# A change to a kernel

A Trainium2 kernel in raw Bass for eight cores. Each change is traced through the code before it is run; then its result is given, and at the end why.

## The inputs

From the reference program:

~~~python
kernel_name = 'mk_vit_tower_d1_tok_img2048_r4_9c4b92'
~~~

The reference program's inputs, by name, type and shape, before any split over the cores:

~~~text
x: float32 [16, 192, 64, 2]
L0_tok_log_dt: float32 [192]
L0_tok_B_ri: float32 [192, 64, 2]
L0_tok_inv_A_real: float32 [192, 64]
L0_tok_A_imag: float32 [192, 64]
L0_attn_qk_w: float32 [512, 512]
L0_attn_vg_w: float32 [1024, 512]
L0_attn_o_w: float32 [512, 512]
L0_attn_a_w: float32 [16, 512]
L0_attn_b_w: float32 [16, 512]
L0_attn_b_bias: float32 [16]
L0_attn_beta_bias: float32 [16]
L0_attn_A_log: float32 [16]
L0_attn_dt_bias: float32 [16]
L0_attn_q_conv_w: float32 [256, 1, 4]
L0_attn_k_conv_w: float32 [256, 1, 4]
L0_attn_v_conv_w: float32 [512, 1, 4]
L0_ffn_gate_up_packed: int32 [2816, 64]
L0_ffn_gate_up_scales: float16 [4, 2816]
L0_ffn_down_packed: int32 [512, 176]
L0_ffn_down_scales: float16 [11, 512]
~~~

## The kernel

This version passes the check below. Parts that the changes do not touch are left out, as marked.

~~~python
import math
from contextlib import ExitStack
import concourse.bass as bass
from concourse import mybir
F32 = mybir.dt.float32
F16 = mybir.dt.float16
F8 = mybir.dt.float8e4
I32 = mybir.dt.int32
ALU = mybir.AluOpType
ACT = mybir.ActivationFunctionType
X = mybir.AxisListType.X
CORES = 8
P = 128
B = 2
T = 192
C = 512
N = 64
H, DK, DV = 16, 16, 32
TC = P // B
NCH = T // TC
SUB = 16
NS = TC // SUB
HH, H8 = 2, 8
U = B * HH
KC = C // P
TAPS = 4
HIST = TAPS - 1
NM = 8
# ... lines 29 to 32 left out
NA, NB = 16, 32
HT = T // 2
TP = 16
PC = TC // (2 * TP)
# ... lines 37 to 39 left out
FROM_PSUM, ROOM_IN_PSUM = 4, 5
SAMPLES = U * NS
PAIR, COLS = 2 * SUB, 3 * 2 * SUB
# ... lines 43 to 49 left out
EPS_LN, EPS_L2, EPS_O, EPS_Y = 1e-5, 1e-6, float(2.0 ** -23), 1e-6
PZ = 2 * SUB + 4
FP8_SCALE = 64.0
# ... lines 53 to 63 left out
IN_BANK_6 = OUT_BANK.count(6)
RSQRT_FIRST = -(2.0 ** (-13 / 27))
RSQRT_BITS = 0x5EF9DF25 - (1 << 31)
# ... lines 67 to 73 stand in the diff
UNPACK_AFTER = {2: 0, 3: 1, 6: 5, 7: 6, 4: 3}
UP_HALF = UPW // 2
EARLY = (NS - 1) * H8
SPAN = EARLY + NS * H8
PAIRS = [(m, min(2, KF - m)) for m in range(0, KF, 2)]
def program(nc, ins, out):
    ctx = ExitStack()
    def sb(name, shape, dt=F32):
        return ctx.enter_context(nc.sbuf_tensor(name, shape, dt))
    def sem(name):
        return ctx.enter_context(nc.semaphore(name))
# ... lines 85 to 91 stand in the diff
        by_row = by_row.rearrange("p (z n) -> p z n", z=4)
        lower = lower.rearrange("p (k i j) -> p k i j", k=2, j=SUB)
        taps = taps.rearrange("p (m q) -> p m q", q=TAPS)
        shift = sb("shift", [P, 2], I32)
        decay_rate = sb("decay_rate", [P, 1])
# ... lines 97 to 107 left out
        htok, xn, xT = sb("htok", [P, NCH, C]), sb("xn", [P, C]), sb("xT", [P, KC, P])
        hsb, sq = sb("hsb", [P, C]), xn
# ... lines 110 to 112 left out
        gate = sb("gate", [P, KC, P])
        arena = sb("arena", [P, SAMPLES * COLS + SAMPLES * 2 * PAIR])
        tpk = arena[:, 0:SAMPLES * COLS].rearrange("p (n x) -> p n x", x=COLS)
        kksb = arena[:, SAMPLES * COLS:].rearrange("p (n x) -> p n x", x=2 * PAIR)
# ... lines 117 to 120 left out
        kkp, zp = sb("kkp", [P, SUB, PAIR]), sb("zp", [P, 4, SUB])
        inv, inv_t = sb("inv", [P, 2, SUB]), sb("inv_t", [P, 2, SUB])
        mask_q = sb("mask_q", [P, SUB, SUB])
        gw = sb("gw", [P, 12, SUB])
        gp = sb("gp", [P, 2, 2 * SUB])
# ... lines 126 to 128 left out
        zsb = am[0:2 * H, 0:P]
# ... lines 130 to 147 left out
                code_, scale_ = own[:, k * C:(k + 1) * C], own[:, 2 * C + k * C // 2:2 * C + (k + 1) * C // 2]
                nib = own[:, 3 * C:4 * C]
            return code_.bitcast(I32), scale_.bitcast(F16), nib.bitcast(I32), width
# ... lines 151 to 157 stand in the diff
        def sems(prefix, names):
            return [sem(prefix + n) for n in names.split()]
        const_in, weights_in, exp_in, set_in, x_in, dve_set, sin_in, sin_out = sems("", "const_in weights_in exp_in set_in x_in dve_set sin_in sin_out")
        code_in = [sem("code_in%d" % q) for q in range(len(TILES))]
        unpacked, dve_decoded, pool_decoded = (sem(n) for n in ("unpacked", "dve_decoded", "pool_decoded"))
# ... lines 163 to 171 stand in the diff
        o_sq, o_on, o_g, o_att, o_res = sems("o_", "sq on g att res")
        f_xn, f_xTp, f_xT, f_gu, f_sg, f_hid, f_y, f_sy, f_res, f_out = sems("f_", "xn xTp xT gu sg hid y sy res out")
        dve_done, pool_done, act_done = sem("dve_done"), sem("pool_done"), sem("act_done")
        N_CONST = 2
        def sp_order(made, fetch, load, evacuate, pairwise, invert, samplewise, down):
            load(0)
            load(5)
            load(1)
            made(0)
            fetch(0)
            load(6)
# ... lines 183 to 209 stand in the diff
            codes(0)
            rights(2)
            normalise(0)
            codes(5)
            rights(3)
# ... lines 215 to 221 stand in the diff
            normalise(1)
            masks(0)
            take(0, 1)
            invert(0)
            flip(0)
# ... lines 227 to 230 left out
            renew(0, 0)
            resid(0, 1)
            codes(7)
            renew(0, 1)
            resid(0, 2)
# ... lines 236 to 242 stand in the diff
            growth(1)
            attend(0)
            take(1, 1)
            spans(1)
            codes(3)
# ... lines 248 to 257 left out
            resid(1, 0)
            hidden(0, 5)
            codes(4)
            renew(1, 0)
            resid(1, 1)
# ... lines 263 to 269 stand in the diff
            resid(1, 3)
            renew(1, 3)
            output(1)
            gated(1)
            spans(2)
# ... lines 275 to 305 left out
        def pool_order(lefts, codes):
# ... lines 307 to 312 left out
            codes(1)
            codes(6)
            codes(2)
            lefts(5)
# ... lines 317 to 329 stand in the diff
            take(0, 0)
            gates(0)
            half(3)
            act_qk(0)
            sums(0)
# ... lines 335 to 344 stand in the diff
            half(4)
            opened(0)
            turn(1)
            solve(0)
            start(0, 0)
            start(0, 1)
            take(1, 0)
# ... lines 352 to 363 stand in the diff
            evacuate(1, 1)
            rotate(0)
            spans(1)
            sums(1)
# ... lines 368 to 379 left out
            take(2, 0)
            gates(2)
# ... lines 382 to 389 stand in the diff
            down(0)
            evacuate(2, 1)
            spans(2)
            sums(2)
# ... lines 394 to 510 left out
        def counted(order, names):
            before, passed = {}, dict.fromkeys(names, 0)
            def noting(name):
                def piece(*at_):
                    before[(name, *at_)] = dict(passed)
                    passed[name] += 1
# ... lines 517 to 525 stand in the diff
            if q < UP_PIECES:
                sides = lambda a: a.rearrange("p (a n) -> p a n", a=2)
                return [(sides(wgu[:, k, :])[:, :, q * UP_HALF:(q + 1) * UP_HALF], sides(value[:, k:4 * UPW:4]), sides(scale)) for k in range(KC)]
# ... lines 529 to 532 left out
        def decoded_before(engine, q):
            passed = DECODE[:DECODE.index(q) + 1]
            engine.wait_ge(dve_decoded, sum(DVE_TILES[p] for p in passed))
            engine.wait_ge(pool_decoded, sum(POOL_TILES[p] for p in passed))
# ... lines 537 to 543 left out
        def diagonals_read(engine, q):
            if q == 3:
# ... lines 546 to 555 stand in the diff
            if m < 4:
                return cv[:, m, :].rearrange("p (b t) -> p b t", b=B), lambda a: a
            there = by_sample(cv[:, 4:8, :].rearrange("p m r -> p (m r)"))[:, (m - 4) // 2, (m - 4) % 2]
            return there.rearrange("p (b s) i -> p b s i", b=B), lambda a: a.rearrange("p b (s i) -> p b s i", i=SUB)
# ... lines 560 to 564 left out
        def _(sp):
            sp.dma_start(exps, ins["exps"]).then_inc(exp_in, 16)
            sp.dma_start(xri, ins["x"]).then_inc(x_in, 16)
            sp.dma_start(consts[:], ins["consts"]).then_inc(const_in, 16)
            sp.dma_start(shift[:], ins["shift"]).then_inc(const_in, 16)
            for dst, name in ((wqkv, "wqkv"), (wg, "wg"), (wo, "wo")):
                sp.dma_start(dst[:], ins[name].rearrange("(k p) n -> p k n", p=P)).then_inc(weights_in, 16)
            sp.dma_start(wab[:], ins["wab"].rearrange("(k p) n -> p k n", p=P)).then_inc(weights_in, 16)
            def load_codes(q):
                k = q % 2
                words_, scale, _, _ = cut(q)
                if q in FREED_BY:
                    decoded_before(sp, FREED_BY[q])
                if q < UP_PIECES:
                    cols = slice(q * UPW, (q + 1) * UPW)
                    for half in range(2):
                        sp.dma_start(words_[half * N:(half + 1) * N], ins["gup"][:, cols]).then_inc(code_in[q], 16)
                        for g in range(KC):
                            at_ = half * N + g * 16
                            sp.dma_start(scale[at_:at_ + 16], ins["gus"][g:g + 1, cols].to_broadcast([16, UPW])).then_inc(code_in[q], 16)
                elif q == UP_PIECES:
                    sp.wait_ge(a_h, NCH * PC)
                    sp.dma_start(words_[:, 0:C], ins["dnp"][0:P, :]).then_inc(code_in[q], 16)
                    for g in range(8):
                        sp.dma_start(scale[g * 16:g * 16 + 16, 0:C], ins["dns"][g:g + 1, :].to_broadcast([16, C])).then_inc(code_in[q], 16)
                else:
                    y = q - UP_PIECES - 1
                    rest = ins["dnp"][P + 16 * y:P + 16 * y + 16, :]
                    sp.dma_start(words_[:, 0:C], rest.unsqueeze(1).to_broadcast([16, 8, C])).then_inc(code_in[q], 16)
                    sp.dma_start(scale[:, 0:C], ins["dns"][8 + y:9 + y, :].to_broadcast([P, C])).then_inc(code_in[q], 16)
# ... lines 595 to 615 stand in the diff
            def samplewise(c):
                sp.wait_ge(p_out, 16 * (c + 1))
                if c >= 2:
                    sp.wait_ge(r_o, NS * (c - 1))
                src = pzd[c].rearrange("(n h) i x -> (h i) n x", h=H8)
                sp.dma_start(pzh[:, c % 2], src).then_inc(p_in, 16)
            def down(c):
                sp.wait_ge(f_res, c + 1)
# ... lines 624 to 631 stand in the diff
        def _(dve):
            count = [0]
            def go(i):
                count[0] += 1
                i.then_inc(dve_done, 1)
            def settle():
                dve.wait_ge(dve_done, count[0])
            def step(i):
                go(i)
                settle()
# ... lines 642 to 767 left out
            dve.tensor_tensor(first[:, 0], x1[:, 0], x2[:, 0], ALU.subtract).then_inc(a_first, 1)
            dve.scalar_tensor_tensor(first[:, 1], x1[:, 1], -1.0, x2[:, 1], ALU.mult, ALU.subtract).then_inc(a_first, 1)
# ... lines 770 to 776 stand in the diff
                right = rights_[:, i % 2]
                if i >= 2:
                    dve.wait_ge(a_h, i - 1)
                dve.wait_ge(a_neg, 1)
                table, spare = right_powers if i < FROM_PSUM else powers, room if i < ROOM_IN_PSUM else ee
# ... lines 782 to 793 left out
            def lefts(i):
# ... lines 795 to 809 left out
            def codes(q):
# ... lines 811 to 852 left out
            def triangle(a, size):
                each = a.rearrange("p (g x) -> p g x", x=17 * 2 * size)
# ... lines 855 to 861 stand in the diff
                    dve.wait_ge(b_tap, NM * (c - 1) + 4 * half + 4)
                ms = range(4 * half, 4 * half + 4)
                for q in range(1, TAPS if c else 0):
                    for m in ms:
                        there, like = conv_rows(m)
                        i = dve.scalar_tensor_tensor(there, like(cb[:, m, :, q:q + TC]), taps[:, m, q:q + 1], there, ALU.mult, ALU.add)
                        i.then_inc(b_conv, 1) if half == 0 and (q, m) == (TAPS - 1, ms[-1]) else go(i)
# ... lines 869 to 873 left out
                    mixed = cv[:, 4:8, :].rearrange("p m r -> p (m r)") if c else ps[:, 4, :]
                    dve.transpose(vt[:].rearrange("p n v -> p (n v)"), mixed).then_inc(b_vadd, 1)
# ... lines 876 to 895 stand in the diff
                for n in range(4):
                    a, b = gp[:, n % 2], gp[:, (n + 1) % 2]
                    step(dve.tensor_tensor(b[:, SUB:], a[:, SUB:], a[:, SUB - 2 ** n:2 * SUB - 2 ** n], ALU.add))
                total = gp[:, 0, SUB:]
                step(dve.tensor_tensor(dec[:], total.unsqueeze(1).to_broadcast(full), total.unsqueeze(2).to_broadcast(full), ALU.subtract))
                dve.tensor_scalar(dec[:], dec[:], 0.0, None, ALU.min).then_inc(p_dif, 1)
            def masks(c):
# ... lines 903 to 913 left out
                step(dve.tensor_tensor(dec[:], dec[:], lower[:, 0].rearrange("p i j -> p j i"), ALU.mult))
                dve.tensor_tensor(dec[:], dec[:], gw[:, 10, :].unsqueeze(1).to_broadcast(full), ALU.mult).then_inc(p_mask, 1)
            def flip(c):
# ... lines 917 to 923 stand in the diff
                step(dve.tensor_copy(tm[:, 16:256:34], am[:, 16:256:34]))
                (ta, tb, to), (_, _, ao) = triangle(tm[:], 2), triangle(am[:], 2)
                by_a, by_b = (a[:, :, 1:2, 0].to_broadcast([P, 4, 2]) for a in (ta, tb))
                turn = xm[:, 0:8].rearrange("p (g i) -> p g i", i=2)
# ... lines 928 to 952 left out
            def unit_parts(c, s):
                here = slice(s, SAMPLES, NS)
                grown = [pzh[:, c % 2, here, 2 * SUB + x:2 * SUB + x + 1].to_broadcast([P, U, DV]) for x in (1, 2, 3)]
                return (here, lambda a: a.rearrange("p (u v) -> p u v", u=U), *grown)
            def resid(c, s):
                n = NS * c + s
                here, by_unit, grown_k, _, decay = unit_parts(c, s)
# ... lines 960 to 963 left out
                dve.tensor_tensor(rr[:], carry[:, 0], vsb[:, c % 2, here, :], ALU.subtract).then_inc(r_r, 1)
                dve.wait_ge(r_s, n)
                step(dve.tensor_tensor(carry[:, 1], state[:], decay, ALU.mult))
            def renew(c, s):
                n = NS * c + s
                here, by_unit, _, grown_q, _ = unit_parts(c, s)
                dve.wait_ge(r_zk, n + 1)
                dve.tensor_tensor(state[:], carry[:, 1], by_unit(ps[:, 3, 0:P]), ALU.subtract).then_inc(r_s, 1)
                step(dve.tensor_tensor(carry[:, 2], by_unit(ps[:, 3, P:2 * P]), grown_q, ALU.mult))
                dve.wait_ge(o_on, c)
                dve.tensor_tensor(osb[:, here, :], carry[:, 2], by_unit(ps[:, 3, 2 * P:3 * P]), ALU.subtract).then_inc(r_o, 1)
            def output(c):
                total, root, spare = norms[:, 0], norms[:, 1], norms[:, 2]
                dve.wait_ge(o_sq, c + 1)
# ... lines 978 to 984 stand in the diff
                    rsqrt(root, total, spare)
                step(dve.tensor_tensor(osb[:], osb[:], root.unsqueeze(2).to_broadcast([P, SAMPLES, DV]), ALU.mult))
                dve.transpose(yy[:], osb[:].rearrange("p n v -> p (n v)")).then_inc(o_on, 1)
            def gated(c):
                dve.wait_ge(o_on, c + 1)
                dve.wait_ge(b_gate, c + 1)
# ... lines 991 to 993 left out
                for g in range(HH):
                    there, opened = (a[:, 2 * g:2 * g + 2, :].rearrange("p h (n i) -> p h n i", i=SUB) for a in (of, gate))
                    i = dve.tensor_tensor(there, by_sample(yy[:])[:, g], opened, ALU.mult)
                i.then_inc(o_g, 1)
            def attend(c):
                dve.wait_ge(o_att, c + 1)
                dve.tensor_tensor(htok[:, c, :], htok[:, c, :], ps[:, OUT_BANK[c], :], ALU.add).then_inc(o_res, 1)
# ... lines 1001 to 1008 left out
            def down(c):
                st = stat[:, c, 1]
                dve.wait_ge(f_sy, c + 1)
                if ("down", c) not in ROOT_ON_ACT:
# ... lines 1013 to 1019 stand in the diff
            def go(i):
                count[0] += 1
                i.then_inc(pool_done, 1)
            def settle():
                pool.wait_ge(pool_done, count[0])
            def step(i):
                go(i)
                settle()
            def lefts(i):
# ... lines 1029 to 1052 left out
            def codes(q):
# ... lines 1054 to 1061 left out
        def _(act):
# ... lines 1063 to 1065 left out
            def table(name):
                if loaded[0] != name:
                    act.preload_act_table_set(name)
                    loaded[0] = name
            def step(i):
                count[0] += 1
                i.then_inc(act_done, 1)
                act.wait_ge(act_done, count[0])
# ... lines 1074 to 1084 left out
            act.activation(powers[:, 3:13:3, :], powers[:, 4:14:3, :], ACT.Copy, scale=-1.0).then_inc(a_neg, 1)
            act.wait_ge(a_pow, 5)
            act.wait_ge(a_neg, 1)
            act.activation(right_powers, powers[:, 0:14, 0:FROM_PSUM * TP], ACT.Copy).then_inc(a_ps, 1)
            act.wait_ge(a_pow, 8)
            act.activation(powers[:, 16:26:3, :], powers[:, 15:25:3, :], ACT.Copy, scale=-1.0).then_inc(a_neg, 1)
            act.wait_ge(a_neg, 2)
            act.wait_ge(a_first, 2)
            act.activation(left_powers, powers[:, 14:26, DVE_LEFTS[0] * TP:(DVE_LEFTS[0] + 1) * TP], ACT.Copy).then_inc(a_ps, 1)
            act.wait_ge(const_in, 16 * N_CONST)
            def diagonals(half):
                for m in range(4 * half, 4 * half + 4):
                    for q in range(TAPS):
# ... lines 1098 to 1104 stand in the diff
                move.then_inc(a_hsb, 1)
# ... lines 1106 to 1115 stand in the diff
                act.wait_ge(l_sum, n["act_qk"])
                act.wait_ge(f_xTp, n["attend"])
                act.wait_ge(f_sy, n["down"])
            def normalise(c):
# ... lines 1120 to 1122 left out
                act.wait_ge(n_scale, before_dve["normalise", c]["normalise"] + before_dve["normalise", c]["attend"] + 1)
                by_root(c, 0)
                rows_used("normalise", c)
                act.activation(xn[:], htok[:, c, :], ACT.Identity, scale=st[:, 9:10], bias=st[:, 11:12]).then_inc(b_xn, 1)
            def turn(c):
                act.wait_ge(b_xTp, c + 1)
                act.wait_ge(b_gp, c)
                act.wait_ge(b_qkv, 2 * c)
                act.wait_ge(b_ab, c)
                act.activation(xT[:].rearrange("p k r -> p (k r)"), ps[:, 4, :], ACT.Copy).then_inc(b_xT, 1)
            def taken(c, half):
                ms = slice(4 * half, 4 * half + 4)
                act.wait_ge(b_qkv, 2 * c + half + 1)
                act.activation(cb[:, ms, :, HIST:], ps[:, 5 - half, :].rearrange("p (m b t) -> p m b t", m=4, b=B), ACT.Copy).then_inc(b_cb, 1)
# ... lines 1137 to 1142 left out
            def take(c, half):
# ... lines 1144 to 1152 left out
            def act_qk(c):
# ... lines 1154 to 1160 left out
            def expand(c):
# ... lines 1162 to 1164 left out
                for which in (1, 0):
                    src = cv[:, 2 * which:2 * which + 2, :].rearrange("p g (n i) -> p g n i", i=SUB)
                    for h in range(2):
                        dst = kq[:, c % 2, :, which, h * SUB:(h + 1) * SUB].rearrange("p (g n) i -> p g n i", g=HH)
                        act.activation(dst, src, ACT.Copy, scale=pairs[:, h:h + 1]).then_inc(k_bd, 1)
            def solve(c):
                act.wait_ge(p_in, 16 * (c + 1))
                act.wait_ge(r_z, HH * c)
                for h in range(2):
                    dst = tpk[:, :, 0:2 * PAIR].rearrange("p n (z x) -> p n z x", z=2)[:, :, :, h * SUB:(h + 1) * SUB]
                    src = pzh[:, c % 2, :, 0:2 * SUB].rearrange("p n (z x) -> p n z x", z=2)
                    act.activation(dst, src, ACT.Copy, scale=pairs[:, h:h + 1]).then_inc(r_sol, 1)
            def sums(c):
# ... lines 1178 to 1181 left out
                inverse_root(inv[:], zp[:, 2:4, :], total, 1.0, eps[:, 1:2]).then_inc(l_in, 1)
            def gates(c):
                act.wait_ge(b_ab, c + 1)
# ... lines 1185 to 1193 stand in the diff
                if c >= 2:
                    act.wait_ge(r_r, NS * (c - 1))
                act.activation(vsb[:, c % 2], vt[:], ACT.Silu).then_inc(v_sb, 1)
            def opened(c):
                table(SILU_SET)
# ... lines 1199 to 1212 stand in the diff
                act.activation(dec[:], dec[:], ACT.Exp).then_inc(p_dec, 1)
# ... lines 1214 to 1220 stand in the diff
                for q in range(2):
                    i = act.activation(dst[:, :, q], src[:, :, q], ACT.Copy)
                i.then_inc(k_sb, 1)
            def start(c, g):
                if c >= 2:
                    act.wait_ge(r_zk, NS * (c - 1))
                act.wait_ge(r_z, HH * c + g + 1)
                act.activation(zz[:, c % 2, g * B * NS:(g + 1) * B * NS, :].rearrange("p n x -> p (n x)"), ps[:, 1 + g, :], ACT.Copy).then_inc(r_zp, 1)
            def output(c):
                act.wait_ge(r_o, NS * (c + 1))
                act.wait_ge(o_g, c)
# ... lines 1232 to 1238 stand in the diff
                if ("attend", c) in ROOT_ON_ACT:
                    table(EXP_SET)
                act.wait_ge(n_scale, before_dve["attend", c]["normalise"] + before_dve["attend", c]["attend"] + 1)
# ... lines 1242 to 1244 left out
                act.activation(xn[:].rearrange("p (k s w) -> p k s w", k=KC, s=2), src, ACT.Identity, scale=st[:, 9:10], bias=st[:, 11:12]).then_inc(f_xn, 1)
            def rotate(c):
                act.wait_ge(f_xTp, c + 1)
                act.wait_ge(f_gu, len(PAIRS) * c)
                act.activation(x2T[:].rearrange("p k r -> p (k r)"), ps[:, OUT_BANK[c], :], ACT.Copy).then_inc(f_xT, 1)
            def hidden(c, j):
# ... lines 1251 to 1256 left out
                act.activation(sg[:, n % 2, 0:w * P], ps[:, 4 + n % 2, 0:w * P], ACT.Silu, scale=FP8_SCALE).then_inc(f_sg, 1)
            def down(c):
# ... lines 1259 to 1262 left out
                rows_used("down", c)
                squares = act.activation(xn[:], ps[:, 6, :], ACT.Square, accum_out=st[:, 12:13])
                if ("down", c) in ROOT_ON_ACT:
# ... lines 1266 to 1272 stand in the diff
            pe.wait_ge(dve_set, 1)
            def emptied_4(*piece):
                n = before_pe[piece]
                pe.wait_ge(b_xT, n["normalise"])
                pe.wait_ge(b_cb, n["project"] // 2 * 2)
                pe.wait_ge(b_vadd, n["conv"] // 2)
                if n["hidden"]:
                    pe.wait_ge(f_hid, (n["hidden"] + 1) // 2 * 2 - 1)
            def emptied_5(*piece):
                n = before_pe[piece]
                pe.wait_ge(l_in, n["sums"])
                pe.wait_ge(b_silu, min(n["conv"], 1))
                if n["project"]:
                    pe.wait_ge(b_cb, (n["project"] + 1) // 2 * 2 - 1)
                pe.wait_ge(f_hid, n["hidden"] // 2 * 2)
# ... lines 1288 to 1294 stand in the diff
                pe.wait_ge(f_res, n["down"])
            def emptied_for_attend(*piece):
# ... lines 1297 to 1299 left out
                else:
                    n = before_pe[piece]
                    pe.wait_ge(a_hsb, 2 * NCH)
                    pe.wait_ge(o_res, n["attend"])
                    pe.wait_ge(f_xT, n["rotate"])
# ... lines 1305 to 1312 left out
            def tok(i):
# ... lines 1314 to 1321 left out
                for t in range(TP):
                    g, q = t % 4, i % PC * (TP // 4) + t // 4
                    for r in range(2):
                        for h in range(2):
                            part = slice(h * N, (h + 1) * N)
                            dst = ps[32 * g:32 * g + 32, 7 * h, 2 * P + q * NB:2 * P + (q + 1) * NB]
                            x = pe.matmul(dst, lefts_[part, i % 2, r, t, :], rights_[part, i % 2, r, t, :], start=(r == 0), stop=(r == 1))
                x.then_inc(a_h, 1)
            def normalise(c):
# ... lines 1331 to 1341 left out
            def conv(half):
# ... lines 1343 to 1345 left out
                for m in range(4 * half, 4 * half + 4):
                    if half:
                        dst = by_sample(ps[:, 4, :])[:, m // 2 % 2, m % 2].rearrange("p (b s) i -> p b s i", b=B)
                    else:
                        dst = ps[:, 5, m * P:(m + 1) * P].rearrange("p (b s i) -> p b s i", b=B, i=SUB)
# ... lines 1351 to 1353 left out
            def ab(c):
# ... lines 1355 to 1358 left out
            def spread(c):
# ... lines 1360 to 1367 left out
            def opened(c):
# ... lines 1369 to 1374 left out
            def sums(c):
# ... lines 1376 to 1383 left out
            def gram(c):
# ... lines 1385 to 1432 left out
            def attend(c):
# ... lines 1434 to 1436 left out
            def rotate(c):
# ... lines 1438 to 1460 left out
            def down(c):
# ... lines 1462 to 1466 left out
def kernel(**inputs):
# ... lines 1468 to 1478 left out
        return np.concatenate(sides, axis=2).reshape(-1, FG)
    def by_side(a):
        return np.moveaxis(a.reshape(*a.shape[:-1], NCH, 2, HT // NCH), -2, 0).reshape(2, *a.shape[:-1], HT)
    def by_pair(a):
        return np.tile(a.reshape(HH, 1, 1, H8), (1, B, NS, 1)).reshape(P, 1)
# ... lines 1484 to 1494 left out
    consts = {
        "ident": np.eye(P), "pairs": p[:, None] // SUB % 2 == np.arange(2)[None, :],
        "by_head": EARLY + p[:, None] // DK == np.arange(SPAN)[None, :],
        "by_row": np.concatenate([(p[:, None] // H8 == z) & (EARLY + p[:, None] % H8 == np.arange(SPAN)[None, :]) for z in range(4)], axis=1),
# ... lines 1499 to 1505 stand in the diff
    each = [{"x": np.ascontiguousarray(np.moveaxis(by_side(x[c * B:(c + 1) * B].transpose(2, 3, 0, 1)), -2, -1).reshape(P, 2, HT, B))} for c in range(CORES)]
    shapes = {**host, **each[0]}
    aps = {k: nc.dram_tensor("in_" + k, v.shape, mybir.dt.from_np(v.dtype), kind="ExternalInput").ap() for k, v in shapes.items()}
    o = nc.dram_tensor("out_0", (B, T, C), F32, kind="ExternalOutput").ap()
# ... lines 1510 to 1513 left out
~~~

## The check

Each version is built for the chip and then run in the instruction-level simulator with its race detector on. The run must end, and the outputs must be finite and agree with the reference within bounds. A version can fail by a data race, a semaphore race, a deadlock, NaN or inf, wrong values, a read of memory that it has not written, or a refusal by the build. The simulator fills memory that was never written with NaN and refuses most reads of bytes that still belong to an earlier tile.

## Change 1, to the kernel above

~~~diff
--- before.py
+++ after.py
@@ -67,7 +67,7 @@
 CODE_LOADS = [10] * UP_PIECES + [9] + [2] * (KF - DOWN_TILES)
 WARM = 4
 SILU_SET, EXP_SET, SIN_SET = "silu_and_others", "natural_log_exp_and_others", "trig_and_small"
-ROOT_ON_ACT = {("normalise", 0), ("attend", NCH - 1), ("output", NCH - 1), ("down", NCH - 1)}
+ROOT_ON_ACT = {("normalise", 0), ("normalise", 1), ("normalise", 2), ("attend", NCH - 1), ("output", NCH - 1), ("down", NCH - 1)}
 WORK_LAST = 7
 DECODE = (0, 5, 1, 6, 2, 7, 3, 4)
 FREED_BY = {2: 0, 3: 1, 7: 5}
@@ -85,7 +85,7 @@
     def dram(name, shape):
         return nc.dram_tensor(name, shape, F32, kind="Internal").ap()
     with ctx:
-        names = {"ident": P, "pairs": 2, "by_head": SPAN, "by_row": 4 * SPAN, "lower": 2 * SUB * SUB, "taps": NM * TAPS, "pair_bias": 3, "eps": 4}
+        names = {"ident": P, "pairs": 2, "by_head": SPAN, "by_row": 4 * SPAN, "lower": 2 * SUB * SUB, "taps": NM * TAPS, "pair_bias": 3, "eps": 5}
         consts = sb("consts", [P, sum(names.values())])
         ident, pairs, by_head, by_row, lower, taps, pair_bias, eps = (
             consts[:, a - w:a] for a, w in ((sum(list(names.values())[:n + 1]), w) for n, w in enumerate(names.values())))
@@ -151,7 +151,7 @@
         ps = ctx.enter_context(nc.psum_tensor("ps", [P, 8, 512], F32))
         right_powers = ps[:, 1:3, :].rearrange("p z x -> p (z x)")[:, 0:14 * FROM_PSUM * TP].rearrange("p (k t) -> p k t", k=14)
         left_powers, room = ps[:, 4, 0:12 * TP].rearrange("p (k t) -> p k t", k=12), ps[:, 3, :]
-        hd = dram("h_scratch", (NCH, TC, NA, B, NB))
+        hd = dram("h_scratch", (NCH, B, TC, NA, NB))
         kkd = dram("kk_scratch", (NCH, SAMPLES, H8 // 2, SUB, 2, PAIR))
         pzd = dram("pz_scratch", (NCH, P, SUB, PZ))
         block = ctx.enter_context(nc.Block())
@@ -163,9 +163,10 @@
         a_pow, a_neg, a_first, a_right, a_left, a_turn, a_ps, a_h, a_hsb, a_hout, a_hin = sems("a_", "pow neg first right left turn ps h hsb hout hin")
         n_scale, o_sum, o_root = (sem(n) for n in ("n_scale", "o_sum", "o_root"))
         b_xn, b_xTp, b_xT, b_qkv, b_cb, b_tap, b_conv, b_silu, b_hist, b_vadd, b_vhist, b_diag, b_mixed = sems("b_", "xn xTp xT qkv cb tap conv silu hist vadd vhist diag mixed")
-        b_ab, b_zsb, b_zp, b_zin, b_gp, b_gate = sems("b_", "ab zsb zp zin gp gate")
+        b_ab, b_zsb, b_zp, b_gp, b_gate = sems("b_", "ab zsb zp gp gate")
         l_sq, l_sum, l_in = sems("l_", "sq sum in")
-        k_bd, k_gram, k_sb, k_out, k_in, k_t = sems("k_", "bd gram sb out in t")
+        k_bd, k_gram, k_sb, k_in, k_t = sems("k_", "bd gram sb in t")
+        k_out = [sem("k_out%d" % g) for g in range(HH)]
         v_sb = sem("v_sb")
         p_z, p_e, p_one, p_ln, p_dif, p_dec, p_mask, p_pz, p_out, p_in = sems("p_", "z e one ln dif dec mask pz out in")
         r_sol, r_key, r_z, r_zp, r_ks, r_r, r_zk, r_s, r_o = sems("r_", "sol key z zp ks r zk s o")
@@ -183,27 +184,33 @@
             load(2)
             made(1)
             fetch(1)
-            evacuate(0)
-            pairwise(0)
+            evacuate(0, 0)
+            evacuate(0, 1)
+            pairwise(0, 0)
+            pairwise(0, 1)
             invert(0)
             samplewise(0)
             load(7)
             made(2)
             load(3)
-            evacuate(1)
-            pairwise(1)
+            evacuate(1, 0)
+            evacuate(1, 1)
+            pairwise(1, 0)
+            pairwise(1, 1)
             load(4)
             fetch(2)
             invert(1)
             samplewise(1)
-            evacuate(2)
-            pairwise(2)
+            evacuate(2, 0)
+            evacuate(2, 1)
+            pairwise(2, 0)
+            pairwise(2, 1)
             invert(2)
             down(0)
             samplewise(2)
             down(1)
             down(2)
-        def dve_order(rights, lefts, codes, normalise, take, decays, growth, spans, masks, flip, invert, start, resid, renew, output, gated, attend, hidden, down):
+        def dve_order(rights, lefts, codes, normalise, take, growth, spans, masks, flip, invert, start, resid, renew, output, gated, attend, hidden, down):
             rights(0)
             rights(1)
             lefts(1)
@@ -215,7 +222,6 @@
             codes(1)
             codes(6)
             rights(4)
-            decays(0)
             growth(0)
             take(0, 0)
             spans(0)
@@ -236,7 +242,6 @@
             renew(0, 2)
             resid(0, 3)
             renew(0, 3)
-            decays(1)
             output(0)
             gated(0)
             take(1, 0)
@@ -263,7 +268,6 @@
             take(2, 0)
             renew(1, 1)
             resid(1, 2)
-            decays(2)
             growth(2)
             take(2, 1)
             renew(1, 2)
@@ -317,13 +321,12 @@
             codes(7)
             codes(3)
             codes(4)
-        def act_order(diagonals, half, made, fetch, normalise, turn, take, act_qk, expand, solve, sums, gates, spread, act_v, opened, decays, growth, spans, evacuate, start, output, attend, rotate, hidden, down):
+        def act_order(diagonals, half, made, normalise, turn, take, act_qk, expand, solve, sums, gates, spread, act_v, opened, spans, evacuate, start, output, attend, rotate, hidden, down):
             diagonals(0)
             diagonals(1)
             half(0)
             half(1)
             made(0)
-            fetch(0)
             normalise(0)
             turn(0)
             half(2)
@@ -335,10 +338,8 @@
             expand(0)
             spread(0)
             evacuate(0, 0)
-            decays(0)
             evacuate(0, 1)
             take(0, 1)
-            growth(0)
             spans(0)
             act_v(0)
             normalise(1)
@@ -352,12 +353,10 @@
             gates(1)
             spread(1)
             output(0)
-            decays(1)
             take(1, 1)
             half(5)
             act_qk(1)
             expand(1)
-            growth(1)
             opened(1)
             attend(0)
             evacuate(1, 0)
@@ -382,8 +381,6 @@
             take(2, 1)
             spread(2)
             act_qk(2)
-            decays(2)
-            growth(2)
             expand(2)
             output(1)
             evacuate(2, 0)
@@ -517,9 +514,11 @@
                 return piece
             order(*(noting(name) for name in names))
             return before
-        before_dve = counted(dve_order, ("rights", "lefts", "codes", "normalise", "take", "decays", "growth", "spans", "masks", "flip", "invert", "start", "resid", "renew", "output", "gated", "attend", "hidden", "down"))
-        before_act = counted(act_order, ("diagonals", "half", "made", "fetch", "normalise", "turn", "take", "act_qk", "expand", "solve", "sums", "gates", "spread", "act_v", "opened", "decays", "growth", "spans", "evacuate", "start", "output", "attend", "rotate", "hidden", "down"))
+        before_dve = counted(dve_order, ("rights", "lefts", "codes", "normalise", "take", "growth", "spans", "masks", "flip", "invert", "start", "resid", "renew", "output", "gated", "attend", "hidden", "down"))
+        before_act = counted(act_order, ("diagonals", "half", "made", "normalise", "turn", "take", "act_qk", "expand", "solve", "sums", "gates", "spread", "act_v", "opened", "spans", "evacuate", "start", "output", "attend", "rotate", "hidden", "down"))
         before_pe = counted(pe_order, ("tok", "normalise", "project", "conv", "ab", "spread", "opened", "sums", "gram", "start", "keys", "parts", "attend", "rotate", "hidden", "down_first", "down", "warm"))
+        def rooted(what, c):
+            return sum((what, k) in ROOT_ON_ACT for k in range(c + 1))
         def coded(q):
             value = cut(q)[2].bitcast(F8)
             scale = cut(q)[1]
@@ -546,10 +545,11 @@
                 engine.wait_ge(b_conv, 1)
             if q == 2:
                 engine.wait_ge(b_mixed, 1)
-        def token_rows(g):
-            return hsb[32 * g:32 * g + NA * B, :].rearrange("p (q l) -> p q l", l=NB)
-        def token_major(c, b):
-            return htok[b * TC:(b + 1) * TC, c, :].rearrange("t (a l) -> t a l", l=NB)
+        def token_rows(g, b):
+            return hsb[32 * g + b:32 * g + NA * B:B, :].rearrange("p (q l) -> p q l", l=NB)
+        def send(queue, c, g):
+            for b in range(B):
+                queue.dma_start(hd[c, b, g::4].rearrange("q a l -> a q l"), token_rows(g, b)).then_inc(a_hout, 16)
         units = [(g, b) for g in range(HH) for b in range(B)]
         quads = [slice(PAIR * k, PAIR * (k + 1)) for k in range(P // PAIR)]
         def conv_rows(m):
@@ -595,21 +595,22 @@
             def made(c):
                 sp.wait_ge(a_hsb, 2 * c + 2)
                 for g in range(4 if c else 2):
-                    sp.dma_start(hd[c, g::4].rearrange("q a b l -> (a b) q l"), token_rows(g)).then_inc(a_hout, 16)
+                    send(sp, c, g)
             def fetch(c):
-                sp.wait_ge(a_hout, 16 * 4 * (c + 1))
-                for b in range(B if c else 1):
-                    sp.dma_start(token_major(c, b), hd[c, :, :, b, :]).then_inc(a_hin, 16)
-            def evacuate(c):
-                sp.wait_ge(k_sb, HH * (c + 1))
+                sp.wait_ge(a_hout, 16 * 4 * B * (c + 1))
+                sp.dma_start(htok[:, c, :], hd[c].rearrange("b t a l -> (b t) (a l)")).then_inc(a_hin, 16)
+            def evacuate(c, g):
+                sp.wait_ge(k_sb, HH * c + g + 1)
+                here = slice(g * B * NS, (g + 1) * B * NS)
                 for k, rows_ in enumerate(quads):
-                    dst = kkd[c, :, k].rearrange("n j h x -> j n (h x)")
-                    sp.dma_start(dst, kksb[rows_.start:rows_.start + SUB]).then_inc(k_out, 16)
-            def pairwise(c):
-                sp.wait_ge(k_out, 64 * (c + 1))
+                    dst = kkd[c, here, k].rearrange("n j h x -> j n (h x)")
+                    sp.dma_start(dst, kksb[rows_.start:rows_.start + SUB, here]).then_inc(k_out[g], 16)
+            def pairwise(c, g):
+                sp.wait_ge(k_out[g], 64 * (c + 1))
                 sp.wait_ge(p_pz, c)
+                here = slice(g * B * NS, (g + 1) * B * NS)
                 for h in range(2):
-                    sp.dma_start(kkp[h::2], kkd[c, :, :, :, h].rearrange("n k j x -> (n k) j x")).then_inc(k_in, 16)
+                    sp.dma_start(kkp[g * P // 2 + h:(g + 1) * P // 2:2], kkd[c, here, :, :, h].rearrange("n k j x -> (n k) j x")).then_inc(k_in, 16)
             def invert(c):
                 sp.wait_ge(p_pz, c + 1)
                 sp.dma_start(pzd[c], pz[:]).then_inc(p_out, 16)
@@ -624,8 +625,9 @@
                 for b in range(B):
                     sp.dma_start(out[b, c * TC:(c + 1) * TC, :], htok[b * TC:(b + 1) * TC, c, :]).then_inc(f_out, 16)
             sp_order(made, fetch, load_codes, evacuate, pairwise, invert, samplewise, down)
-            sp.wait_ge(a_hout, 16 * 4 * NCH)
-            sp.wait_ge(k_out, 64 * NCH)
+            sp.wait_ge(a_hout, 16 * 4 * B * NCH)
+            for sent in k_out:
+                sp.wait_ge(sent, 64 * NCH)
             sp.wait_ge(p_out, 16 * NCH)
             sp.wait_ge(f_out, 32 * NCH)
         @block.vector
@@ -770,7 +772,7 @@
             dve.wait_ge(const_in, 16 * N_CONST)
             settle()
             dve.wait_ge(a_first, 2)
-            dve.tensor_tensor(pair_bias[:, 1:2], pair_bias[:, 1:2], pair_bias[:, 2:3], ALU.add).then_inc(dve_set, 1)
+            dve.scalar_tensor_tensor(pair_bias[:, 1:2], pair_bias[:, 1:2], -1.0, pair_bias[:, 2:3], ALU.mult, ALU.subtract).then_inc(dve_set, 1)
             dve.wait_ge(dve_set, 1)
             def rights(i):
                 cols = slice(i * TP, (i + 1) * TP)
@@ -855,7 +857,7 @@
                 at_ = [0, 17 * size, 16 * size]
                 return [each[:, :, o:o + 16 * size].rearrange("p g (r q) -> p g r q", q=16)[:, :, :, 0:size] for o in at_]
             def normalise(c):
-                dve.wait_ge(a_hin, 16 * B * (c + 1))
+                dve.wait_ge(a_hin, 16 * (c + 1))
                 norm(c, 0, htok[:, c, :])
             def take(c, half):
                 if c:
@@ -876,20 +878,15 @@
                 dve.wait_ge(b_vadd if half else b_conv, c + 1)
                 dve.tensor_copy(cb[:, ms[0]:ms[-1] + 1, :, 0:HIST], cb[:, ms[0]:ms[-1] + 1, :, TC:TC + HIST]).then_inc(b_vhist if half else b_hist, 1)
             full = [P, SUB, SUB]
-            def decays(c):
-                dve.wait_ge(b_zin, c + 1)
-                dve.wait_ge(p_pz, c)
-                step(dve.tensor_tensor(gw[:, 0:2, :], zp[:, 0:2, :], pair_bias[:, 0:2].unsqueeze(2).to_broadcast([P, 2, SUB]), ALU.add))
-                go(dve.scalar_tensor_tensor(gw[:, 2, :], gw[:, 0, :], -1.0, gw[:, 0, :], ALU.mult, ALU.min))
-                dve.tensor_scalar(gw[:, 3, :], gw[:, 1, :], -1.0, None, ALU.mult).then_inc(p_z, 1)
             def growth(c):
                 dve.wait_ge(p_e, c + 1)
-                dve.tensor_scalar(gw[:, 4:6, :], gw[:, 4:6, :], 1.0, None, ALU.add).then_inc(p_one, 1)
+                step(dve.tensor_scalar(gw[:, 11, :], gw[:, 5, :], 1.0, None, ALU.add))
+                step(dve.reciprocal(gw[:, 6, :], gw[:, 11, :]))
+                go(dve.tensor_scalar(gw[:, 10, :], gw[:, 6, :], -2.0, None, ALU.mult))
+                dve.tensor_scalar(gw[:, 6, :], gw[:, 6, :], 2.0, None, ALU.mult).then_inc(p_one, 1)
                 dve.wait_ge(p_one, c + 1)
-                step(dve.reciprocal(gw[:, 6, :], gw[:, 5, :]))
-                go(dve.tensor_scalar(gw[:, 10, :], gw[:, 6, :], -2.0, None, ALU.mult))
-                step(dve.tensor_scalar(gw[:, 6, :], gw[:, 6, :], 2.0, None, ALU.mult))
             def spans(c):
+                dve.wait_ge(p_z, c + 1)
                 dve.wait_ge(p_ln, c + 1)
                 step(dve.scalar_tensor_tensor(gw[:, 8, :], gw[:, 0, :], 0.0, gw[:, 7, :], ALU.max, ALU.add))
                 step(dve.tensor_scalar(gp[:, 0, SUB:], gw[:, 8, :], decay_rate[:, 0:1], None, ALU.mult))
@@ -917,7 +914,7 @@
                 dve.wait_ge(k_bd, 4 * c + 2)
                 dve.transpose(kt[:], kq[:, c % 2, :, 1, :]).then_inc(k_t, 1)
             def invert(c):
-                dve.wait_ge(k_in, 32 * (c + 1))
+                dve.wait_ge(k_in, 64 * (c + 1))
                 dve.wait_ge(p_mask, c + 1)
                 step(dve.tensor_tensor(am[:, 0:256].rearrange("p (i j) -> p i j", j=SUB), kkp[:, :, SUB:], dec[:].rearrange("p j i -> p i j"), ALU.mult))
                 go(dve.tensor_tensor(pz[:, :, SUB:2 * SUB], kkp[:, :, 0:SUB], mask_q[:], ALU.mult))
@@ -978,7 +975,7 @@
                 summed = dve.tensor_reduce(total, yy[:].rearrange("p (n v) -> p n v", v=DV), X, ALU.add)
                 if ("output", c) in ROOT_ON_ACT:
                     summed.then_inc(o_sum, 1)
-                    dve.wait_ge(o_root, 1)
+                    dve.wait_ge(o_root, rooted("output", c))
                 else:
                     step(summed)
                     step(dve.tensor_scalar(total, total, 1.0 / DV, EPS_O, ALU.mult, ALU.add))
@@ -1013,7 +1010,7 @@
                     step(dve.tensor_scalar(st[:, 12:13], st[:, 12:13], 1.0 / C, EPS_Y / FP8_SCALE ** 4, ALU.mult, ALU.add))
                     rsqrt(st[:, 13:14], st[:, 12:13], st[:, 14:15], True)
                 dve.scalar_tensor_tensor(htok[:, c, :], ps[:, 6, :], st[:, 13:14], htok[:, c, :], ALU.mult, ALU.add).then_inc(f_res, 1)
-            dve_order(rights, lefts, codes, normalise, take, decays, growth, spans, masks, flip, invert, start, resid, renew, output, gated, attend, hidden, down)
+            dve_order(rights, lefts, codes, normalise, take, growth, spans, masks, flip, invert, start, resid, renew, output, gated, attend, hidden, down)
         @block.gpsimd
         def _(pool):
             count = [0]
@@ -1098,7 +1095,7 @@
                         act.activation(diagonal(m, q), ident, ACT.Copy, scale=taps[:, m, q:q + 1]).then_inc(b_diag, 1)
             def half(i):
                 act.wait_ge(a_h, i + 1)
-                act.wait_ge(a_hout, 16 * 4 * (i // PC))
+                act.wait_ge(a_hout, 16 * 4 * B * (i // PC))
                 part = slice(i % PC * P, (i % PC + 1) * P)
                 for h in range(2):
                     move = act.activation(hsb[:, 2 * P * h:2 * P * (h + 1)][:, part], ps[:, 7 * h, 2 * P:][:, part], ACT.Copy)
@@ -1106,10 +1103,7 @@
             def made(c):
                 act.wait_ge(a_hsb, 2 * c + 2)
                 for g in range(2, 4):
-                    act.dma_start(hd[c, g::4].rearrange("q a b l -> (a b) q l"), token_rows(g)).then_inc(a_hout, 16)
-            def fetch(c):
-                act.wait_ge(a_hout, 16 * 4 * (c + 1))
-                act.dma_start(token_major(c, 1), hd[c, :, :, 1, :]).then_inc(a_hin, 16)
+                    send(act, c, g)
             def rows_used(*piece):
                 n = before_act[piece]
                 act.wait_ge(b_xTp, n["normalise"])
@@ -1185,9 +1179,17 @@
                 act.wait_ge(p_pz, c)
                 act.activation(zsb, ps[0:2 * H, 6, 0:P], ACT.Copy).then_inc(b_zsb, 1)
             def spread(c):
+                table(EXP_SET)
                 act.wait_ge(b_zp, c + 1)
-                act.wait_ge(p_z, c)
-                act.activation(zp[:, 0:2, :], ps[:, 6, P:P + 2 * SUB].rearrange("p (z i) -> p z i", z=2), ACT.Copy).then_inc(b_zin, 1)
+                act.wait_ge(dve_set, 1)
+                act.wait_ge(p_dif, c)
+                act.wait_ge(p_one, c)
+                rate, beta = (ps[:, 6, P + k * SUB:P + (k + 1) * SUB] for k in range(2))
+                step(act.activation(gw[:, 2, :], rate, ACT.Abs, bias=pair_bias[:, 0:1]))
+                act.activation(gw[:, 0, :], rate, ACT.Identity, bias=pair_bias[:, 0:1]).then_inc(p_z, 1)
+                step(act.activation(gw[:, 4, :], gw[:, 2, :], ACT.Exp, scale=-1.0))
+                act.activation(gw[:, 5, :], beta, ACT.Exp, scale=-1.0, bias=pair_bias[:, 1:2]).then_inc(p_e, 1)
+                act.activation(gw[:, 7, :], gw[:, 4, :], ACT.Ln, bias=eps[:, 4:5]).then_inc(p_ln, 1)
             def act_v(c):
                 table(SILU_SET)
                 act.wait_ge(b_vadd, c + 1)
@@ -1199,14 +1201,6 @@
                 act.wait_ge(b_gp, c + 1)
                 act.wait_ge(o_g, c)
                 act.activation(gate[:].rearrange("p m r -> p (m r)"), ps[:, 6, :], ACT.Silu).then_inc(b_gate, 1)
-            def decays(c):
-                table(EXP_SET)
-                act.wait_ge(p_z, c + 1)
-                act.activation(gw[:, 4:6, :], gw[:, 2:4, :], ACT.Exp).then_inc(p_e, 1)
-            def growth(c):
-                table(EXP_SET)
-                act.wait_ge(p_one, c + 1)
-                act.activation(gw[:, 7, :], gw[:, 4, :], ACT.Ln).then_inc(p_ln, 1)
             def spans(c):
                 table(EXP_SET)
                 act.wait_ge(p_dif, c + 1)
@@ -1214,7 +1208,7 @@
                 act.wait_ge(p_mask, c)
                 act.activation(gw[:, 9, :], gp[:, 0, SUB:], ACT.Exp).then_inc(p_dec, 1)
             def evacuate(c, g):
-                act.wait_ge(k_out, 64 * c)
+                act.wait_ge(k_out[g], 64 * c)
                 act.wait_ge(k_gram, HH * c + g + 1)
                 dst = kksb[:, g * B * NS:(g + 1) * B * NS, :].rearrange("p n (h q i) -> p n q h i", h=2, q=2)
                 src = ps[:, 1 + g, :].rearrange("p (n q h i) -> p n q h i", q=2, h=2, i=SUB)
@@ -1232,7 +1226,7 @@
                 act.activation(yy[:], osb[:].rearrange("p n v -> p (n v)"), ACT.Square).then_inc(o_sq, 1)
                 if ("output", c) in ROOT_ON_ACT:
                     table(EXP_SET)
-                    act.wait_ge(o_sum, 1)
+                    act.wait_ge(o_sum, rooted("output", c))
                     inverse_root(norms[:, 1], norms[:, 2], norms[:, 0], 1.0 / DV, eps[:, 2:3]).then_inc(o_root, 1)
             def attend(c):
                 st = stat[:, c, 1]
@@ -1266,7 +1260,7 @@
                     step(squares)
                     squares = inverse_root(st[:, 13:14], st[:, 14:15], st[:, 12:13], 1.0 / C, eps[:, 3:4])
                 squares.then_inc(f_sy, 1)
-            act_order(diagonals, half, made, fetch, normalise, turn, take, act_qk, expand, solve, sums, gates, spread, act_v, opened, decays, growth, spans, evacuate, start, output, attend, rotate, hidden, down)
+            act_order(diagonals, half, made, normalise, turn, take, act_qk, expand, solve, sums, gates, spread, act_v, opened, spans, evacuate, start, output, attend, rotate, hidden, down)
         @block.tensor
         def _(pe):
             pe.wait_ge(const_in, 16 * N_CONST)
@@ -1288,7 +1282,7 @@
             def emptied_6(*piece):
                 n = before_pe[piece]
                 pe.wait_ge(b_zsb, n["ab"])
-                pe.wait_ge(b_zin, n["spread"])
+                pe.wait_ge(p_e, n["spread"])
                 pe.wait_ge(b_gate, n["opened"])
                 pe.wait_ge(o_res, min(n["attend"], IN_BANK_6))
                 pe.wait_ge(f_xT, min(n["rotate"], IN_BANK_6))
@@ -1499,7 +1493,7 @@
         "lower": np.tile(np.concatenate([(i[:, None] > i[None, :]).ravel(), (i[:, None] <= i[None, :]).ravel()]), (P, 1)),
     }
     conv = np.concatenate([g["attn_q_conv_w"], g["attn_k_conv_w"], g["attn_v_conv_w"][lanes]]).reshape(NM, P, TAPS).transpose(1, 0, 2).reshape(P, NM * TAPS)
-    late = [conv, by_pair(g["attn_dt_bias"]), by_pair(g["attn_b_bias"]), by_pair(g["attn_beta_bias"]), np.tile(np.array([EPS_LN, EPS_L2, EPS_O, EPS_Y / FP8_SCALE ** 4]), (P, 1))]
+    late = [conv, by_pair(g["attn_dt_bias"]), by_pair(g["attn_b_bias"]), by_pair(g["attn_beta_bias"]), np.tile(np.array([EPS_LN, EPS_L2, EPS_O, EPS_Y / FP8_SCALE ** 4, 1.0]), (P, 1))]
     host["consts"] = np.concatenate([a.astype(np.float32) for a in [*consts.values(), *late]], axis=1)
     host["shift"] = np.stack([np.where(p < N, 4, 0), 28 - 4 * (p % 8)], axis=1).astype(np.int32)
     host = {k: np.ascontiguousarray(v) for k, v in host.items()}
~~~

### Trace

1. Inventory.
- `ROOT_ON_ACT` gains normalise 1 and 2, and `rooted` replaces the constant 1 in the output waits.
- `eps` grows to 5 columns (host value 1.0).
- `hd` becomes `(NCH, B, TC, NA, NB)`. `token_rows` takes `b`, `send` issues B DMAs, `fetch` is one DMA on SP, and the `a_hout` and `a_hin` counts change.
- `k_out` becomes one semaphore per g, `evacuate` and `pairwise` split by g on SP, and `k_in` goes to 64 per c.
- `b_zin`, the ACT pieces `decays` and `growth`, and the DVE piece `decays` go. ACT `spread` reads PSUM bank 6 directly and fills `gw` rows 2, 0, 4, 5, 7.
- DVE `growth` uses `gw` row 11, `pair_bias` column 1 is negated, and `emptied_6` waits on `p_e`.

2. Roots. Do the new entries break a count? `normalise` on ACT still waits on `n_scale` at its piece count and then calls `by_root(c, 0)`. The bodies of `by_root` and `norm` are left out. Entries for normalise 0 and attend 2 already use this path with c = 0 and c = 2. The only fixed-1 waits printed for the roots are `o_sum` and `o_root`, and `rooted("output", 2)` = 1. The printed lines show no fault.

3. Constants. `eps` is last both in `names` and in `late`, so widening it moves no other slice. The host array holds five values, so `eps[:, 4:5]` is 1.0. Growth is 4 bytes per partition.

4. `send`. For g=3, b=1, `hsb[97:128:2]` gives 16 partitions and `(q l)` = 16×32. The target `hd[c, b, g::4]` is 16×16×32, rearranged to a, q, l. The old row order was a*2+b, and the new slice takes exactly the rows b+2a. At c=0 SP sends g 0,1 (4 DMAs) and ACT sends g 2,3 (4 DMAs), 128 in all. For c>0 SP sends 4×2 = 8, again 128. `16 * 4 * B * (c + 1)` gives 128, 256, 384, which matches in `fetch`, `half` and the final wait.

5. Can increments of c=1 fill the wait for 128? `made(1)` needs `a_hsb` 4, which comes from half(2) and half(3), and half(2) itself waits for `a_hout` 128. No c=1 increment can precede the full 128. The same holds for half(4) at 256. These waits also protect `hsb` from being overwritten while its DMAs read it.

6. `fetch`. `hd[c]` is contiguous, so `(b t) (a l)` is 128×512 and lands in `htok[:, c, :]`. Partition b*64+t is what the old `token_major` filled. One DMA per c gives 16, and DVE waits 16*(c+1). Could fetch(1) satisfy fetch(0)'s wait? Fetch(1) needs half(2). On ACT that follows normalise(0), which waits on `n_scale`, which DVE gives only after `a_hin` 16. Fetch(2) likewise needs half(4), after normalise(1). The removed ACT fetch carried the wait `a_hout` 128; half(2) keeps its own.

7. `evacuate(c, g)`. B*NS = 8, so `here` is 0:8 or 8:16, exactly the half of `kksb` that ACT `evacuate(c, g)` writes. SP waits `k_sb` at 2c+g+1. Four quads give 64 on `k_out[g]` per c. ACT rewrites half g after `k_out[g]` ≥ 64c, so the prior DMA reads of that half are complete. The other half's DMAs touch disjoint bytes.

8. `pairwise(c, g)`. The source has 8×4 = 32 rows, and `kkp[64g+h : 64(g+1) : 2]` has 32 partitions (65..127 for g=1, h=1). Sample n, quad k lands at 2(4n+k)+h, as before. It waits for all 64 of its own `k_out[g]`, and the DRAM half it reads was written only by those. `k_in` receives 2×2×16 = 64 per c, which `invert` awaits. `pairwise(c+1)` needs `p_pz` c+1 from invert(c), so no early increments mix in. SP order still collects both g before pairwise, so the SP block demands no more than before.

9. Bias. Old: gw3 = -(z + b + beta_bias). New: column 1 = -b - beta_bias, and gw5 = exp(-z + column 1), the same value. The write is signalled by `dve_set`, and ACT `spread` waits for `dve_set` 1. Column 0 is loaded constant data.

10. `spread` arithmetic. gw2 = |x| and gw4 = exp(-|x|); the old minimum of x and -x is the same exponent. gw7 = ln(gw4 + 1) through the bias column. gw0 = x is what `spans` takes the max of. DVE makes gw11 = gw5+1, its reciprocal, then ±2 times it, as before. Row 11 exists in the 12-row `gw`. The masks body is partly left out, but a DVE scratch use there would follow the `step`s on row 11 in `growth`, which wait.

11. Are Abs and Identity present in the exp set? The Trainium skill, "ScalarE: Activation LUTs", says cheap functions including identity and abs are in every set, and that this set holds both exp and ln. ScalarE may read PSUM and write SBUF. Does leaving EXP loaded spoil a later Silu? `act_v` and `opened` call `table(SILU_SET)`. The `act_qk` body is left out; before the change act_qk(1) already ran after decays(1) had loaded EXP.

12. Read-after-write in ACT: Abs is a `step` before Exp reads gw2, and the Exp into gw4 is a `step` before Ln. Identity and the beta Exp feed DVE only. DVE `growth` waits `p_e`; `spans` waits `p_z` and `p_ln`, covering gw0 and gw7.

13. Overwrites on the next c. gw0 and gw7 are read in DVE spans(c-1) before `p_dif` = c, which `spread(c)` awaits. gw5 is read by the gw11 step before `p_one` = c, also awaited. gw4's earlier Ln read precedes `p_ln`, hence `p_dif`. The removed DVE wait on `p_pz` guarded work that was DVE-issued; growth(1) follows invert(0) on that same queue, its gw11 `step` waits on a DVE instruction issued after invert(0)'s last read of gw6 before gw6 is rewritten, and gw6 and gw10 are written and, in the printed lines, read by DVE only. For growth(2) the printed DVE order is partial; the old decays(2) at that spot needed `p_pz` 2, so invert(1) must come earlier.

14. In `growth` the gw10 instruction uses `go` and the last uses `p_one`. Is gw10 settled before masks? `spans` runs a `step` whose wait covers the full `dve_done` count. gw6's writer is covered by the `p_one` wait. The in-place gw6 write follows the gw10 read with no wait between them, as the same pair did in the old `growth`, which passes the check.

15. Bank 6. PE reuse waits `p_e` at the spread count. The beta Exp is the last bank-6 read in `spread`: Abs is stepped, and Identity precedes it on ACT, a strict FIFO. The Ln in `spread` reads gw4, not PSUM. One `p_e` per c equals the old `b_zin` count, so no collision opens.

16. Deadlock? spread(1) needs `p_dif` 1 and `p_one` 1; ACT spans(0), placed earlier, already waits `p_dif` 1. spread(2) needs both at 2, and ACT spans(1) comes earlier in its list. DVE growth(2) sits right where decays(2) already needed spread(2), and no longer needs later ACT pieces. No new cycle.

17. Weighing. Every changed count matches its increments and no printed byte loses its guard. The riskiest new access is ACT writing `gw` rows 0, 5 and 7 while DVE still used the previous c; `act.wait_ge(p_dif, c)` and `act.wait_ge(p_one, c)` close it. What remains uncertain is in the left-out bodies of `by_root`, `act_qk` and masks. The forecast is a pass.

Verdict before the run: it passes the check (chance of passing: 86 in 100).

### Result

The version passed the check.

## Why change 1 passed

A near version produced NaN or inf:

~~~text
NonfiniteError: h_scratch has 32768 nan elements, 50%
~~~

From that version to this one (the hunks that bear on the fault; 3 others are left out):

~~~diff
--- before.py
+++ after.py
@@ -549,11 +548,7 @@
         def token_rows(g, b):
             return hsb[32 * g + b:32 * g + NA * B:B, :].rearrange("p (q l) -> p q l", l=NB)
-        MADE = [PC * 4 * B, 4 * B, 4 * B]
-        def moved_out(c):
-            return 16 * sum(MADE[:c])
-        def send(queue, c, g, part):
-            qs = slice(part * (TP // 4), (part + 1) * (TP // 4)) if part is not None else slice(0, PC * TP // 4)
+        def send(queue, c, g):
             for b in range(B):
-                queue.dma_start(hd[c, b, g::4].rearrange("q a l -> a q l")[:, qs], token_rows(g, b)[:, qs]).then_inc(a_hout, 16)
+                queue.dma_start(hd[c, b, g::4].rearrange("q a l -> a q l"), token_rows(g, b)).then_inc(a_hout, 16)
         units = [(g, b) for g in range(HH) for b in range(B)]
         quads = [slice(PAIR * k, PAIR * (k + 1)) for k in range(P // PAIR)]
@@ -598,10 +593,10 @@
                     sp.dma_start(words_[:, 0:C], rest.unsqueeze(1).to_broadcast([16, 8, C])).then_inc(code_in[q], 16)
                     sp.dma_start(scale[:, 0:C], ins["dns"][8 + y:9 + y, :].to_broadcast([P, C])).then_inc(code_in[q], 16)
-            def made(c, part=None):
-                sp.wait_ge(a_hsb, 2 * c + (2 if part is None else part + 1))
-                for g in range(2 if part == 1 else 4):
-                    send(sp, c, g, part)
+            def made(c):
+                sp.wait_ge(a_hsb, 2 * c + 2)
+                for g in range(4 if c else 2):
+                    send(sp, c, g)
             def fetch(c):
-                sp.wait_ge(a_hout, moved_out(c + 1))
+                sp.wait_ge(a_hout, 16 * 4 * B * (c + 1))
                 sp.dma_start(htok[:, c, :], hd[c].rearrange("b t a l -> (b t) (a l)")).then_inc(a_hin, 16)
             def evacuate(c, g):
@@ -1101,13 +1096,13 @@
             def half(i):
                 act.wait_ge(a_h, i + 1)
-                act.wait_ge(a_hout, moved_out(i // PC))
+                act.wait_ge(a_hout, 16 * 4 * B * (i // PC))
                 part = slice(i % PC * P, (i % PC + 1) * P)
                 for h in range(2):
                     move = act.activation(hsb[:, 2 * P * h:2 * P * (h + 1)][:, part], ps[:, 7 * h, 2 * P:][:, part], ACT.Copy)
                 move.then_inc(a_hsb, 1)
-            def made(c, part):
-                act.wait_ge(a_hsb, 2 * c + part + 1)
+            def made(c):
+                act.wait_ge(a_hsb, 2 * c + 2)
                 for g in range(2, 4):
-                    send(act, c, g, part)
+                    send(act, c, g)
             def rows_used(*piece):
                 n = before_act[piece]
~~~

The easiest place to break was the trip of the token rows through `hd`, because the change rewrites every send and merges the fetches. `hd[c, b, g::4]` has 64/4 = 16 values of q. `half` fills `hsb` in two column blocks: for each i it copies 128 columns at `2 * P * h` for h = 0 and 1, so i even gives q 0..3 and 8..11, and i odd gives q 4..7 and 12..15.

The passing line sends all 16: `hd[c, b, g::4].rearrange("q a l -> a q l"), token_rows(g, b)`, after `sp.wait_ge(a_hsb, 2 * c + 2)` (the ACT `made` has the same wait).

The near version cut q with `qs`: `slice(0, 4)`, `slice(4, 8)`, or `slice(0, PC * TP // 4)` = `slice(0, 8)`. Values 8..15 were never sent, since each piece took only the h = 0 block. For one c, `hd` has 2·64·16·32 = 65536 elements; half is 32768, the count and the 50% in the message. Its counts were consistent: `MADE` is 16, 8, 8 DMAs, and 8 + 4 + 4 fits c = 0 if SP ran `made(0, 0)` and `made(0, 1)` and ACT ran `made(0, 1)`, as the bodies suggest (the near version's call lists are not printed). A full semaphore count therefore released the fetch over unwritten DRAM. The deciding rule comes from the code's shapes and the checker's NaN fill.

The trace in hindsight. The forecast was right. Step 4 decided it: it took `(q l)` as 16×32, which is every q of `hd`, and it recounted the semaphore at 128 per c; steps 5 and 6 closed the order of the counts. One detail of step 6 is false: the removed ACT `fetch(0)` waited for `16 * 4 * (c + 1)` = 64, not 128, because the old code sent one DMA per g. Nothing rests on it, since `half(2)` has its own wait, now 128. The result settles, for the simulator, the doubts about the left-out `by_root`, `act_qk` and masks bodies in steps 2, 10, 11 and 17. Step 6 rested on the left-out `norm` for who raises `n_scale`. The trace named no fault. The chip was not run.

To carry over. When a transfer through scratch is split or re-sliced, multiply out the elements that the sends write and compare them with what the fetch reads, following how the source is laid out in blocks; a semaphore total counts DMAs and does not show coverage.
